# A change to a kernel

A Trainium2 kernel in raw Bass. Each change is traced through the code before it is run; then its result is given, and at the end why.

## The inputs

From the reference program:

~~~python
kernel_name = 'mk_macaron_d1_jaxref_r8_d97eaf'
_drawn_inputs = setup_inputs
def setup_inputs(seed: int=0):
    np.random.seed(seed)
    _w = jnp.asarray
    def _L0_attn_setup():
        import jax, jax.numpy as jnp
        import numpy as np
        HIDDEN = 128
        TILE = 128
        key = jax.random.key(seed)
        ks = jax.random.split(key, 9)
        B, S, D = (2, 512, HIDDEN)
        s = 1.0 / np.sqrt(D)
        return {'batch': jax.random.normal(ks[0], (B, S, D), jnp.float32), 'Wq': jax.random.normal(ks[1], (D, D), jnp.float32) * s, 'bq': jax.random.normal(ks[2], (D,), jnp.float32) * 0.01, 'Wk': jax.random.normal(ks[3], (D, D), jnp.float32) * s, 'bk': jax.random.normal(ks[4], (D,), jnp.float32) * 0.01, 'Wv': jax.random.normal(ks[5], (D, D), jnp.float32) * s, 'bv': jax.random.normal(ks[6], (D,), jnp.float32) * 0.01, 'Wo': jax.random.normal(ks[7], (D, D), jnp.float32) * s, 'bo': jax.random.normal(ks[8], (D,), jnp.float32) * 0.01}
    _L0_attn_in = _L0_attn_setup()
    def _L0_ffn_setup():
        import jax, jax.numpy as jnp
        import numpy as np
        TOP_K = 2
        E = 8
        D = 128
        F = 256
        B, S = (2, 128)
        key = jax.random.key(seed)
        ks = jax.random.split(key, 8)
        sc = 0.02
        return {'x_bsD': jax.random.normal(ks[0], (B, S, D), dtype=jnp.float32), 'router_DE': jax.random.normal(ks[1], (D, E), dtype=jnp.float32) * sc, 'w_in_shared_FD': jax.random.normal(ks[2], (F, D), dtype=jnp.float32) * sc, 'w_out_shared_DF': jax.random.normal(ks[3], (D, F), dtype=jnp.float32) * sc, 'w_swiglu_FD': jax.random.normal(ks[4], (F, D), dtype=jnp.float32) * sc, 'w_in_eDF': jax.random.normal(ks[5], (E, D, F), dtype=jnp.float32) * sc, 'w_swiglu_eDF': jax.random.normal(ks[6], (E, D, F), dtype=jnp.float32) * sc, 'w_out_eFD': jax.random.normal(ks[7], (E, F, D), dtype=jnp.float32) * sc}
    _L0_ffn_in = _L0_ffn_setup()
    _d = {'L0_attn_batch': _L0_attn_in['batch'], 'L0_attn_Wq': _L0_attn_in['Wq'], 'L0_attn_bq': _L0_attn_in['bq'], 'L0_attn_Wk': _L0_attn_in['Wk'], 'L0_attn_bk': _L0_attn_in['bk'], 'L0_attn_Wv': _L0_attn_in['Wv'], 'L0_attn_bv': _L0_attn_in['bv'], 'L0_attn_Wo': _L0_attn_in['Wo'], 'L0_attn_bo': _L0_attn_in['bo'], 'L0_ffn_router_DE': _L0_ffn_in['router_DE'], 'L0_ffn_w_in_shared_FD': _L0_ffn_in['w_in_shared_FD'], 'L0_ffn_w_out_shared_DF': _L0_ffn_in['w_out_shared_DF'], 'L0_ffn_w_swiglu_FD': _L0_ffn_in['w_swiglu_FD'], 'L0_ffn_w_in_eDF': _L0_ffn_in['w_in_eDF'], 'L0_ffn_w_swiglu_eDF': _L0_ffn_in['w_swiglu_eDF'], 'L0_ffn_w_out_eFD': _L0_ffn_in['w_out_eFD']}
    _x0 = _d['L0_attn_batch']
    _d['L0_attn_batch'] = jax.random.normal(jax.random.fold_in(jax.random.key(seed), 1), (16, 512, 128), dtype=_x0.dtype)
    del _x0
    return _d
def setup_inputs(seed=0):
    import zlib
    import numpy as np
    out = dict(_drawn_inputs(seed))
    spreads = {}
    factors = {'L0_attn_bq': 8.0,
     'L0_attn_bk': 8.0,
     'L0_attn_bv': 5.242,
     'L0_attn_bo': 5.433,
     'L0_ffn_router_DE': 8.0,
     'L0_ffn_w_in_shared_FD': 6.836,
     'L0_ffn_w_out_shared_DF': 6.76,
     'L0_ffn_w_swiglu_FD': 6.826,
     'L0_ffn_w_in_eDF': 8.0,
     'L0_ffn_w_swiglu_eDF': 8.0,
     'L0_ffn_w_out_eFD': 8.0}
    for name, (base, spread) in spreads.items():
        noise = np.random.default_rng([zlib.crc32(name.encode()), seed]).standard_normal(out[name].shape)
        drawn = base * np.exp(spread * noise) if base else spread * noise
        out[name] = jnp.asarray(drawn.astype(out[name].dtype))
    for name, factor in factors.items():
        out[name] = (out[name] * factor).astype(out[name].dtype)
    return out
~~~

## The kernel

This version passes the check below. Parts that the changes do not touch are left out, as marked.

~~~python
from contextlib import ExitStack
import concourse.bass as bass
from concourse import mybir
F32 = mybir.dt.float32
F32R = mybir.dt.float32r
BF16 = mybir.dt.bfloat16
I32 = mybir.dt.int32
U32 = mybir.dt.uint32
ACT = mybir.ActivationFunctionType
ALU = mybir.AluOpType
AXX = mybir.AxisListType.X
P = 128
BT = 4
TOPK = 2
EPS = 1e-5
ds = bass.ds
class Steps:
    def __init__(self, eng, sem, n=0):
        self.eng, self.sem, self.n = eng, sem, n
    def did(self, ins):
        ins.then_inc(self.sem, 1)
        self.n += 1
        return ins
    def mark(self):
        return self.sem, self.n
    def settle(self):
        self.eng.wait_ge(self.sem, self.n)
def macaron(nc, batch, wq, bq, wk, bk, wv, bv, wo, bo, router, w_in_sh, w_out_sh, w_sw_sh,
            w_in_e, w_sw_e, w_out_e, out):
    B, S, D = batch.shape
    E, _, F = w_in_e.shape
    N = B * S
    T = N // P
    NB = T // BT
    W = BT * P
    G = S // P
    FC = F // P
    assert D == P and S == W and FC == 2 and E == 8
    CAP = N + 2 * P
    SLOTS = 8
    XB = 10
    NT = TOPK * T // 2 + E - 1
    NW = -(-NT // SLOTS)
    NTAB = NW * SLOTS
    DUMMY = 8
    assert NTAB - TOPK * T // 2 <= DUMMY
    AT_DEST, AT_GATE = D, D + 1
    ROW = D + 2
    PADS = TOPK * N
    SCALE = float(D) ** -0.5
    SENT = BT * TOPK * 16
    RB = 4
# ... lines 53 to 58 stand in the diff
    LAST_OF = {hi - 1: g for g, (lo, hi) in enumerate(GROUPS)}
    FIRST_OF = {lo: g for g, (lo, hi) in enumerate(GROUPS)}
    x_t = batch.rearrange("b (j p) d -> p (b j) d", p=P)
    out_t = out.rearrange("b (j p) d -> p (b j) d", p=P)
    pairs = nc.dram_tensor("pairs", [E * CAP + DUMMY * 2 * P, ROW], F32).ap()
    results = nc.dram_tensor("results", [PADS + (E + DUMMY) * 2 * P, D], F32).ap()
    results_t = results[0:PADS, :].rearrange("(k t p) d -> p k t d", k=TOPK, p=P)
    with ExitStack() as ctx:
        def sb(name, shape, dt=F32, mem=ctx):
            return mem.enter_context(nc.sbuf_tensor(name, shape, dt))
        def sem(name):
            return ctx.enter_context(nc.semaphore(name))
        def sems(name, n):
            return [sem(f"{name}{i}") for i in range(n)]
        bank = [ctx.enter_context(nc.psum_tensor(f"bank{i}", [P, 512], F32)) for i in range(8)]
        X = sb("X", [P, T, D])
        XTR = sb("XTR", [P, N])
        WE = sb("WE", [P, E * 4 * F], F32R)
        WOE = sb("WOE", [P, E * FC * D])
        SHH = sb("SHH", [P, 2 * F], F32R)
        SHL = sb("SHL", [P, 2 * F], F32R)
        WOS = sb("WOS", [P, FC, D])
        WT = sb("WT", [P, 3, D])
        RT = sb("RT", [P, E])
        bq_s = sb("bq_s", [P, 1])
        bk_s = sb("bk_s", [P, 1])
        bias3 = sb("bias3", [3, 2, D], BF16)
        ident = sb("ident", [P, P])
        before = sb("before", [P, P], BF16)
        ones = sb("ones", [P, P], BF16)
        expert_no = sb("expert_no", [P, E])
        region = sb("region", [P, E])
        next_row = sb("next_row", [P, E])
# ... lines 92 to 97 stand in the diff
        places = sb("places", [1, SLOTS])
        upto = sb("upto", [1, E, E])
        tile_i = sb("tile_i", [1, NTAB], I32)
        expert_of = sb("expert_of", [1, NTAB])
        row_of = sb("row_of", [1, NTAB], I32)
        words_f = sb("words_f", [1, NW])
        words_of = sb("words_of", [1, NW], I32)
        tcnt = sb("tcnt", [1, 4, E])
        tcnt_i = sb("tcnt_i", [1, 2, E], I32)
        tee = sb("tee", [1, E, E])
        tot_t = sb("tot_t", [1, 3, NTAB])
        tbl_s = sb("tbl", [1, NTAB, E])
        SC = sb("SC", [P, BT, E])
        TOP = sb("TOP", [P, 2, BT, 8])
        TOPI = sb("TOPI", [P, BT, 8], U32)
        TNH = sb("TNH", [P, 2, BT, TOPK])
        HOT = sb("HOT", [P, BT, TOPK, E])
        HOTB = sb("HOTB", [P, BT + 2, E], BF16)
        CUMB = sb("CUMB", [P, BT, E], BF16)
        RANK = sb("RANK", [P, BT, E])
        PICK = sb("PICK", [P, BT, TOPK, E])
        POS = sb("POS", [P, RB, BT, TOPK], U32)
        vec = sem("vector_steps")
        act_s = sem("scalar_steps")
        pool_s = sem("pool_steps")
        k = dict((n, sem(n)) for n in (
            "router_loaded weights_loaded small_loaded bias_loaded prep_turned prep_split prep_folded prep_done consts "
            "table_done pads_known pads_written padded "
            "std1 stats1 normed xt_turned xt_copied xt_split scored topped gate_raw gated picked ranked "
            "rank_taken pay1 pay2 placed up0 up1 silu0 silu1 hid0 hid1 down shared_added xt_high weights_high "
            "half_added xs_scaled xs_turned xs_high xs_low e_weights e_up0 e_up1 e_silu e_hid e_down e_out "
            "summed a_added a_stats a_log a_rstd a_shift a_normed a_turned a_copied q_made k_made v_made "
            "q_ready k_ready v_ready weighed updated r_stats r_log r_rstd kept_split combined").split())
        x_loaded = sems("x_loaded", len(GROUPS))
        y_loaded = sems("y_loaded", 2)
# ... lines 133 to 138 stand in the diff
        s_made = sems("s_made", BT)
        m_ready = sems("m_ready", BT)
        probs_ready = sems("probs_ready", BT)
        scaled = sems("scaled", 2)
        p_turned = sems("p_turned", BT)
        p_copied = sems("p_copied", BT)
        av_made = sems("av_made", BT)
        def x_block(b):
            return X[:, BT * b:BT * b + BT, :]
        def x_tile(b, j):
            return X[:, BT * b + j:BT * b + j + 1, :]
        def chunk(ap, j):
            return ap[:, j * P:(j + 1) * P]
        block = ctx.enter_context(nc.Block())
        vec_at = [0]
        def pe_rank(pe, n, to):
            pe.wait_ge(k["picked"], n + 1)
            if n:
                pe.wait_ge(k["rank_taken"], n)
            pe.matmul(to[:, 64:64 + (BT + 1) * E], before[:, :], HOTB[:, 1:BT + 2, :].rearrange("p j e -> p (j e)"),
                      start=True, stop=False)
            pe.matmul(to[:, 64 + E:64 + (BT + 1) * E], ones[:, :], CUMB[:, :, :].rearrange("p j e -> p (j e)"),
                      start=False, stop=True).then_inc(k["ranked"], 1)
        def pe_turn(pe, n, pay, to):
            pe.wait_ge(k["normed"], n + 1)
            for j in range(BT):
                mm = pe.transpose(chunk(to, j), pay[:, 0, j, 0:D], ident[:, :])
            mm.then_inc(k["xt_turned"], 1)
        def pe_score(pe, n, xt):
            pe.wait_ge(k["xt_copied"], n + 1)
            if n:
                pe.wait_ge(k["topped"], n)
            for j in range(BT):
                mm = pe.matmul(bank[1][:, j * E:(j + 1) * E], chunk(xt, j), RT[:, :], start=True, stop=True)
            mm.then_inc(k["scored"], 1)
        def dve_top(dve, st, n):
            dve.wait_ge(k["scored"], n + 1)
            st.did(dve.tensor_copy(SC[:, :, :].rearrange("p j e -> p (j e)"), bank[1][:, 0:BT * E]))
            st.settle()
            for j in range(BT):
                ins = dve.max(TOP[:, n % 2, j, :], SC[:, j, :])
            ins.then_inc(k["topped"], 1)
        def dve_pick(dve, st, n):
            dve.wait_ge(k["topped"], n + 1)
            for j in range(BT):
                ins = dve.max_index(TOPI[:, j, :], TOP[:, n % 2, j, :], SC[:, j, :])
            st.did(ins)
            st.settle()
            st.did(dve.tensor_tensor(HOT[:, :, :, :],
                                     TOPI[:, :, 0:TOPK].unsqueeze(3).to_broadcast([P, BT, TOPK, E]),
                                     expert_no[:, :].unsqueeze(1).unsqueeze(1).to_broadcast([P, BT, TOPK, E]),
                                     ALU.is_equal))
            st.settle()
            st.did(dve.tensor_tensor(HOTB[:, 1:BT + 1, :], HOT[:, :, 0, :], HOT[:, :, 1, :], ALU.add))
            st.settle()
            st.did(dve.tensor_tensor(CUMB[:, :, :], HOTB[:, 1:BT + 1, :], HOTB[:, 0:BT, :], ALU.add))
            st.settle()
            dve.tensor_tensor(CUMB[:, 2:BT, :], CUMB[:, 2:BT, :], CUMB[:, 0:BT - 2, :], ALU.add).then_inc(k["picked"], 1)
        def dve_place(dve, st, n, buf, ranks):
            dve.wait_ge(k["ranked"], n + 1)
            st.did(dve.tensor_tensor(RANK[:, :, :], ranks[:, 64:64 + BT * E].rearrange("p (j e) -> p j e", e=E),
                                     next_row[:, :].unsqueeze(1).to_broadcast([P, BT, E]), ALU.add))
            st.settle()
            dve.tensor_tensor(next_row[:, :], ranks[:, 64 + BT * E:64 + (BT + 1) * E], next_row[:, :], ALU.add)\
                .then_inc(k["rank_taken"], 1)
            st.did(dve.tensor_tensor(PICK[:, :, :, :], HOT[:, :, :, :],
                                     RANK[:, :, :].unsqueeze(2).to_broadcast([P, BT, TOPK, E]), ALU.mult))
            st.settle()
            with nc.allow_low_precision(reason="row numbers: whole, below 2^24"):
                dve.tensor_reduce(POS[:, buf, :, :], PICK[:, :, :, :], AXX, ALU.add).then_inc(k["placed"], 1)
        def pool_scatter(pool, n, buf, pay, sent):
            pool.wait_ge(k["pay1"], n + 1)
            pool.wait_ge(k["gated"], n + 1)
            pool.wait_ge(k["placed"], n + 1)
            for j in range(BT):
                for c in range(TOPK):
                    pool.indirect_dma_start(pairs, bass.IndirectOffsetOnAxis(ap=POS[:, buf, j, c:c + 1], axis=0),
                                            pay[:, c, j, :], None).then_inc(sent, 16)
        def dve_table_ends(dve, st, ffn):
            dve.wait_ge(k["rank_taken"], NB * (ffn + 1))
# ... lines 219 to 228 left out
            st.did(dve.tensor_tensor(tee[:, :, :], upto[:, :, :], tiles.unsqueeze(1).to_broadcast([1, E, E]), ALU.mult))
# ... lines 230 to 239 left out
        def dve_table_rows(dve, st):
            tbl, tiles = tbl_s[:, :, :], tcnt[:, 1, :]
            ex, gone, row = tot_t[:, 0, :], tot_t[:, 1, :], tot_t[:, 2, :]
            st.did(dve.tensor_tensor(tbl, tbl, tiles.unsqueeze(1).to_broadcast([1, NTAB, E]), ALU.mult))
# ... lines 244 to 246 left out
            st.did(dve.tensor_tensor(expert_of[:, :].rearrange("a (r u) -> a r u", u=SLOTS),
                                     expert_of[:, :].rearrange("a (r u) -> a r u", u=SLOTS),
                                     places[:, :].unsqueeze(1).to_broadcast([1, NW, SLOTS]), ALU.mult))
            st.settle()
            st.did(dve.tensor_tensor(row, tile_no[:, :], gone, ALU.subtract))
            st.did(dve.tensor_scalar(ex, ex, float(CAP), None, ALU.mult))
            st.did(dve.tensor_reduce(words_f[:, :], expert_of[:, :].rearrange("a (r u) -> a r u", u=SLOTS), AXX, ALU.add))
            st.settle()
            st.did(dve.scalar_tensor_tensor(out=row_of[:, :], in0=row, scalar=float(2 * P), in1=ex,
                                            op0=ALU.mult, op1=ALU.add))
            st.did(dve.tensor_copy(words_of[:, :], words_f[:, :]))
            st.settle()
            dve.tensor_copy(next_row[:, :], region[:, :]).then_inc(k["table_done"], 1)
        def dve_table(dve, st, ffn):
            dve_table_ends(dve, st, ffn)
            dve_table_experts(dve, st)
            dve_table_rows(dve, st)
        def sp_pad(sp, ffn):
            sp.wait_ge(k["pads_known"], ffn + 1)
            sp.wait_ge(k["consts"], 2)
            pads = [sp.alloc_register(f"pad{ffn}_{e}") for e in range(E)]
            sp.reg_load(pads, pad_at[0:1, :])
            for e in range(E):
                row = sp.snap(pads[e], min_val=e * CAP, max_val=e * CAP + N)
                sp.dma_start(pairs[ds(row, 2 * P), :].rearrange("(h p) r -> p h r", p=P), pad_rows[:, 2 * e:2 * e + 2, :]).then_inc(k["padded"], 16)
            sp.wait_ge(k["padded"], 16 * E * (ffn + 1))
        with ExitStack() as mem:
# ... lines 274 to 279 left out
            stage = sb("stage", [P, E * 2 * F], mem=mem)
            wst = sb("wst", [P, 6, D], mem=mem)
            wqo = sb("wqo", [P, 4, D], mem=mem)
            SHT = sb("SHT", [P, 2 * F], mem=mem)
# ... lines 284 to 378 left out
            def _(act):
# ... lines 380 to 390 left out
                def copy(b):
# ... lines 392 to 394 left out
                    act.activation(XT1[:, b % RB, :], bank[0][:, :], ACT.Copy).then_inc(k["xt_copied"], 1)
                def high(b):
                    if b >= RB:
                        act.wait_ge(k["up1"], b - RB + 1)
                    act.activation(XTH[:, b % RB, :], bank[0][:, :], ACT.Copy).then_inc(k["xt_high"], 1)
                def gate(b):
                    act.wait_ge(k["topped"], b + 1)
                    act.activation(TNH[:, b % 2, :, :], TOP[:, b % 2, :, 0:TOPK], ACT.Tanh, scale=0.5)\
# ... lines 403 to 409 left out
                act.activation(bq_s[:, :], bq_s[:, :], ACT.Copy, scale=SCALE).then_inc(act_s, 1)
                for i in range(-2, NB):
                    if 0 <= i + 1 < NB:
                        high(i + 1)
# ... lines 414 to 425 left out
                    if i == 6:
                        act.wait_ge(k["weights_loaded"], 48)
                        act.activation(WE[:, :].rearrange("p (e h f) -> p e h f", e=E, h=2)[:, :, 0, :],
                                       stage[:, :].rearrange("p (e f) -> p e f", e=E), ACT.Copy).then_inc(k["weights_high"], 1)
            @block.vector
            def _(dve):
# ... lines 432 to 447 left out
                def norm(b):
# ... lines 449 to 452 left out
                    for j in range(BT):
                        t = BT * b + j
                        ins = dve.tensor_scalar(PAY[:, b % RB, 0, j:j + 1, 0:D], x_tile(b, j), MV[:, t, 0:1],
                                                RST[:, t:t + 1], ALU.subtract, ALU.mult)
                    ins.then_inc(k["normed"], 1)
                def gate(b):
# ... lines 459 to 461 left out
                    dve.tensor_scalar(PAY[:, b % RB, :, :, AT_GATE:AT_GATE + 1],
                                      TNH[:, b % 2, :, :].rearrange("p j c -> p c j").unsqueeze(3),
                                      0.5, 0.5, ALU.mult, ALU.add).then_inc(k["gated"], 1)
# ... lines 465 to 470 left out
                def product(b, c):
                    dve.wait_ge(k[f"silu{c}"], b + 1)
                    dve.tensor_tensor(HID[:, b % 3, c * W:(c + 1) * W], bank[3 + 2 * c][:, :], SSG[:, c, :], ALU.mult)\
                       .then_inc(k[f"hid{c}"], 1)
                def add(b):
                    dve.wait_ge(k["down"], b + 1)
                    dve.scalar_tensor_tensor(out=x_block(b), in0=bank[6][:, :].rearrange("p (j d) -> p j d", d=D),
                                             scalar=0.5, in1=x_block(b), op0=ALU.mult, op1=ALU.add)\
                       .then_inc(k["shared_added"], 1)
                def shared_weights():
# ... lines 481 to 484 left out
                    dve.tensor_copy(WOS[:, :, :].rearrange("p n d -> p (n d)"), bank[4][:, 0:F])
# ... lines 486 to 495 left out
                def bias_weights():
# ... lines 497 to 503 left out
                    st.did(dve.tensor_scalar(bias_mask[:, 0, :, :], bias_part[:, 0, :, :], ident[0:3, 0:1], None, ALU.mult))
                    st.settle()
                    st.did(dve.scalar_tensor_tensor(out=bias_mask[:, 1, :, :], in0=bias_part[:, 1, :, :],
                                                    scalar=ident[0:3, 1:2], in1=bias_mask[:, 0, :, :],
                                                    op0=ALU.mult, op1=ALU.add))
                    st.settle()
                    st.did(dve.scalar_tensor_tensor(out=bias3[:, :, :], in0=bias_part[:, 2, :, :],
                                                    scalar=ident[0:3, 2:3], in1=bias_mask[:, 1, :, :],
                                                    op0=ALU.mult, op1=ALU.add))
                    st.settle()
                def weights_low(part):
                    dve.wait_ge(k["weights_high"], 1)
                    two = slice(part * E // 4, (part + 1) * E // 4)
                    we = WE[:, :].rearrange("p (e h f) -> p e h f", e=E, h=2)[:, two, :, :]
# ... lines 518 to 556 left out
            def _(pe):
                def up(b, c):
# ... lines 559 to 566 left out
                    for g in range(2):
                        ps = bank[2 + 2 * c + g]
                        w = slice(g * F + c * P, g * F + (c + 1) * P)
# ... lines 570 to 624 left out
        def pe_shared(pe, lo, hi, KH, KL, HID):
            for i in range(lo - 1, hi):
                if i + 1 < hi:
                    b = i + 1
                    for c in range(FC):
                        pe.wait_ge(k["kept_split"], b - WOVEN + 1)
                        pe.wait_ge(k[f"hid{c}"], NB - WOVEN + b)
                        for g in range(2):
                            ps = bank[2 + 2 * c + g]
                            w = slice(g * F + c * P, g * F + (c + 1) * P)
# ... lines 635 to 647 left out
        def act_kept_high(act, b, lo, KH):
            act.wait_ge(k["xt_copied"], NB + b + 1)
            if b >= lo + 2:
                act.wait_ge(k["up1"], NB - WOVEN + b - 1)
            act.activation(KH[:, b % 2, :], XTR[:, W * b:W * (b + 1)], ACT.Copy).then_inc(k["xt_high"], 1)
        def act_shared(act, lo, hi, KH, SSG):
            for i in range(lo - 2, hi - 1):
                if lo + 2 <= i + 2 < hi:
                    act_kept_high(act, i + 2, lo, KH)
                if i + 1 >= lo:
                    for c in range(FC):
                        act.wait_ge(k[f"up{c}"], NB - WOVEN + i + 2)
                        act.activation(SSG[:, c, :], bank[2 + 2 * c][:, :], ACT.Silu).then_inc(k[f"silu{c}"], 1)
        def dve_shared_step(dve, i, lo, hi, KH, KL, SSG, HID):
            if lo <= i + 2 < hi:
                b = i + 2
                dve.wait_ge(k["xt_high"], NB - WOVEN + b + 1)
                dve.tensor_tensor(KL[:, b % 2, :], XTR[:, W * b:W * (b + 1)], KH[:, b % 2, :].bitcast(F32),
                                  ALU.subtract).then_inc(k["kept_split"], 1)
            if lo <= i + 1 < hi:
                b = i + 1
                for c in range(FC):
                    dve.wait_ge(k[f"silu{c}"], NB - WOVEN + b + 1)
                    dve.tensor_tensor(HID[:, b % 2, c * W:(c + 1) * W], bank[3 + 2 * c][:, :], SSG[:, c, :], ALU.mult)\
                       .then_inc(k[f"hid{c}"], 1)
            if lo <= i < hi:
                dve.wait_ge(k["down"], NB - WOVEN + i + 1)
                dve.scalar_tensor_tensor(out=x_block(i), in0=bank[6][:, :].rearrange("p (j d) -> p j d", d=D),
                                         scalar=0.5, in1=x_block(i), op0=ALU.mult, op1=ALU.add)\
                   .then_inc(k["shared_added"], 1)
        def experts(ffn):
            done = NT * ffn
            with ExitStack() as own:
                mem = ctx if ffn else own
                XS = sb(f"XS{ffn}", [P, XB, 2, ROW], mem=mem)
                YO = sb(f"YO{ffn}", [P, XB, 2, D], mem=mem)
                XG = sb(f"XG{ffn}", [P, 2, 2, D], mem=mem)
                XSH = sb(f"XSH{ffn}", [P, 2, 2 * P], F32R, mem=mem)
                XSL = sb(f"XSL{ffn}", [P, 2, 2 * P], F32R, mem=mem)
                WX = sb(f"WX{ffn}", [P, 2, 2, 2 * F], F32R, mem=mem)
                SG = sb(f"SG{ffn}", [P, 2, FC * 2 * P], mem=mem)
                HT = sb(f"HT{ffn}", [P, 2, FC * 2 * P], mem=mem)
                halves = 2 * WOVEN if ffn else 0
                ALL = NT + halves
                past = NT * ffn
                gap = NT / (halves + 1)
                tile_at, half_at = [], []
                for i in range(NT):
                    if len(half_at) < halves and i >= gap * (len(half_at) + 1):
                        half_at.append(len(tile_at))
                        tile_at.append(None)
                    tile_at.append(i)
                def is_half(n):
                    return tile_at[n] is None
                def halves_to(n):
                    return half_at.index(n) + 1
                def half_of(n):
                    return EARLY + half_at.index(n) // 2, half_at.index(n) % 2
                def half_x(n):
                    b, h = half_of(n)
                    return XTR[:, W * b + 2 * P * h:W * b + 2 * P * (h + 1)]
                def slot(i):
                    return (done + i) % XB
                def turns(i):
                    return (done + i) // XB
                class Numbers:
                    def __init__(self, eng, name):
                        self.eng = eng
                        self.words = [eng.alloc_register(f"{name}_word{ffn}_{i}") for i in range(2)]
                        self.numbers = [eng.alloc_register(f"{name}_expert{ffn}_{i}") for i in range(4)]
                    def load_word(self, r):
                        self.eng.reg_load(self.words[r % 2], words_of[0:1, r:r + 1])
                    def unpack(self, i):
                        n = self.numbers[i % 4]
                        self.eng.reg_alu(n, self.words[i // SLOTS % 2], 3 * (i % SLOTS), ALU.logical_shift_right)
                        self.eng.reg_alu(n, n, E - 1, ALU.bitwise_and)
                    def ahead(self, i):
                        if i % SLOTS == 0:
                            self.load_word(i // SLOTS)
                        self.unpack(i)
                    def expert(self, i):
# ... lines 729 to 746 stand in the diff
                        dve.tensor_tensor(XSL[:, n % 2, :], x, XSH[:, n % 2, :].bitcast(F32),
                                          ALU.subtract).then_inc(k["xs_low"], 1)
                    def half_add(n):
                        b, h = half_of(n)
                        dve.wait_ge(k["e_down"], past + n + 1)
                        half = X[:, BT * b + 2 * h:BT * b + 2 * h + 2, :]
# ... lines 753 to 774 stand in the diff
                        u = slot(i)
                        pool.wait_ge(k["e_out"], done + i + 1)
                        for j in range(2):
# ... lines 778 to 783 stand in the diff
                    sp.wait_ge(k["table_done"], ffn + 1)
                    for r in range(NW):
                        sp.reg_load(rows, row_of[0:1, r * SLOTS:(r + 1) * SLOTS])
                        if r == 0:
                            sp.wait_ge(k["shared_added"], NB + EARLY if ffn else NB)
                            sent = scattered2 if ffn else scattered1
                            for n, s in enumerate(sent):
                                sp.wait_ge(s, SENT * len(range(n, NB, len(sent))))
                        for u in range(min(SLOTS, NT - r * SLOTS)):
                            row = sp.snap(rows[u], min_val=0, max_val=E * CAP + (DUMMY - 1) * 2 * P)
                            i = r * SLOTS + u
                            if turns(i):
                                sp.wait_ge(y_sent[slot(i)], 32 * turns(i))
                            sp.dma_start(XS[:, slot(i), :, :], pairs[ds(row, 2 * P), :].rearrange("(j p) r -> p j r", p=P))\
                                .then_inc(xs_loaded[slot(i)], 16)
                @block.scalar
                def _(act):
# ... lines 801 to 843 stand in the diff
                    no = Numbers(pe, "pe")
                    def up(n):
                        hi, lo = XSH[:, n % 2, :], XSL[:, n % 2, :]
                        pe.wait_ge(k["xs_low"], past + n + 1)
                        if is_half(n):
                            wh, wl = SHH[:, :], SHL[:, :]
                        else:
                            pe.wait_ge(k["e_weights"], done + tile_at[n] + 1)
                            wh, wl = WX[:, n % 2, 0, :], WX[:, n % 2, 1, :]
                        for g in range(2):
                            for c in range(FC):
                                w = slice(g * F + c * P, g * F + (c + 1) * P)
                                ps = bank[2 + 2 * g + n % 2][:, c * 2 * P:(c + 1) * 2 * P]
                                pe.matmul(ps, wl[:, w], hi, start=True, stop=False)
                                pe.matmul(ps, wh[:, w], lo, start=False, stop=False)
                                mm = pe.matmul(ps, wh[:, w], hi, start=False, stop=True)
                            mm.then_inc(k[f"e_up{g}"], 1)
                    def turn(n):
                        i = tile_at[n]
                        pe.wait_ge(k["xs_scaled"], 2 * (done + i) + 2)
                        for j in range(2):
                            mm = pe.transpose(chunk(bank[i % 2], j), XG[:, i % 2, j, :], ident[:, :])
                        mm.then_inc(k["xs_turned"], 1)
                    def down(n):
                        e = None if is_half(n) else no.expert(tile_at[n])
                        pe.wait_ge(k["e_hid"], past + n + 1)
                        if n >= 2 and is_half(n - 2):
                            pe.wait_ge(k["half_added"], halves_to(n - 2))
                        elif n >= 2:
                            pe.wait_ge(k["e_out"], done + tile_at[n - 2] + 1)
                        for j in range(2):
                            for c in range(FC):
                                w = WOS[:, c, :] if is_half(n) else WOE[:, ds(e * FC * D + c * D, D)]
                                mm = pe.matmul(chunk(bank[6 + n % 2], j),
                                               HT[:, n % 2, (2 * c + j) * P:(2 * c + j + 1) * P],
                                               w, start=(c == 0), stop=(c == FC - 1))
                        mm.then_inc(k["e_down"], 1)
                    no.ahead(0)
                    for i in range(-2, ALL + 1):
                        if 0 <= i < ALL:
                            up(i)
                            if i + 1 < ALL and not is_half(i + 1):
                                no.ahead(tile_at[i + 1])
                        if i + 2 < ALL and not is_half(i + 2):
                            turn(i + 2)
                        if 0 <= i - 1 < ALL:
                            down(i - 1)
        experts(0)
        with ExitStack() as mem:
            PAY = sb("PAY2", [P, AB, TOPK, BT, ROW], mem=mem)
            Y2 = sb("Y2", [P, 2, TOPK, BT, D], mem=mem)
            AN = sb("AN", [P, 2, BT, D], mem=mem)
            AXT = sb("AXT", [P, 2, W], mem=mem)
            QT = sb("QT", [P, 2, W], mem=mem)
            KT = sb("KT", [P, 2, W], mem=mem)
            V = sb("V", [P, 2, G, D], mem=mem)
            PR = sb("PR", [P, 2, BT, W], mem=mem)
            PT = sb("PT", [P, 2, W], mem=mem)
            NM = sb("NM", [P, 2, BT, G], mem=mem)
            SUM = sb("SUM", [P, 2, BT, G], mem=mem)
            WR = sb("WR", [P, BT, G], mem=mem)
            WS = sb("WS", [P, BT, G], mem=mem)
            WN = sb("WN", [P, BT, 1], mem=mem)
            WG = sb("WG", [P, BT, G], mem=mem)
            SA = sb("SA", [P, BT, 6], mem=mem)
            MA = sb("MA", [P, 4, BT, 2], mem=mem)
            LA = sb("LA", [P, BT], mem=mem)
            RA = sb("RA", [P, 4, BT], mem=mem)
            NA = sb("NA", [P, 4, BT], mem=mem)
            SR = sb("SR", [P, BT, 6], mem=mem)
            MR = sb("MR", [P, 4, BT, 2], mem=mem)
            LR = sb("LR", [P, BT], mem=mem)
            RR = sb("RR", [P, 4, BT], mem=mem)
            GE = sb("GE", [P, 2, BT, TOPK], mem=mem)
            KH = sb("KHa", [P, EARLY, W], F32R, mem=mem)
            KL = sb("KLa", [P, EARLY, W], F32R, mem=mem)
            SSG = sb("SSGa", [P, FC, W], mem=mem)
# ... lines 921 to 923 left out
            def _(sp):
                for u, s in enumerate(y_sent):
# ... lines 926 to 975 left out
            def _(dve):
                st = Steps(dve, vec, vec_at[0])
                dve.wait_ge(k["table_done"], 1)
# ... lines 979 to 987 left out
                def shift(b):
                    dve.wait_ge(k["a_rstd"], b + 1)
                    dve.scalar_tensor_tensor(out=NA[:, b % 4, :], in0=MA[:, b % 4, :, 0], scalar=-1.0, in1=RA[:, b % 4, :],
                                             op0=ALU.mult, op1=ALU.mult).then_inc(k["a_shift"], 1)
# ... lines 992 to 995 left out
                def weigh(b):
# ... lines 997 to 1001 left out
                    st.did(dve.tensor_tensor(WS[:, :, :], WR[:, :, :], sm, ALU.mult))
# ... lines 1003 to 1005 left out
                    st.did(dve.scalar_tensor_tensor(out=WS[:, :, :], in0=WN[:, :, :].to_broadcast([P, BT, G]), scalar=1e-6,
                                                    in1=sm, op0=ALU.add, op1=ALU.mult))
                    st.settle()
                    dve.reciprocal(WG[:, :, :], WS[:, :, :]).then_inc(k["weighed"], 1)
                def scale(b, h):
# ... lines 1011 to 1013 left out
                    dve.tensor_tensor(e4, e4, w4.unsqueeze(2).to_broadcast([P, 2 * G, P]), ALU.mult)\
# ... lines 1015 to 1029 left out
                def norm(b):
# ... lines 1031 to 1033 left out
                    for j in range(BT):
                        ins = dve.scalar_tensor_tensor(out=PAY[:, b % AB, 0, j:j + 1, 0:D], in0=x_tile(b, j),
                                                       scalar=MR[:, b % 4, j, 0:1],
                                                       in1=RR[:, b % 4, j:j + 1].unsqueeze(2).to_broadcast([P, 1, D]),
                                                       op0=ALU.subtract, op1=ALU.mult)
# ... lines 1039 to 1055 left out
                def early_product(b, c):
                    dve.wait_ge(k[f"silu{c}"], NB + b + 1)
                    dve.tensor_tensor(HID[:, b % 2, c * W:(c + 1) * W], bank[EARLY_BANKS[c][1]][:, :], SSG[:, c, :],
                                      ALU.mult).then_inc(k[f"hid{c}"], 1)
                def early_add(b):
                    dve.wait_ge(k["down"], NB + b + 1)
                    dve.scalar_tensor_tensor(out=x_block(b), in0=bank[7][:, :].rearrange("p (j d) -> p j d", d=D),
                                             scalar=0.5, in1=x_block(b), op0=ALU.mult, op1=ALU.add)\
                       .then_inc(k["shared_added"], 1)
                for i in range(-3, NB + 3):
                    if 0 <= i + 3 < NB:
                        moments_a(i + 3)
                    if 0 <= i - 1 < NB:
                        weigh(i - 1)
                        scale(i - 1, 0)
# ... lines 1071 to 1080 left out
                    if 0 <= i - 1 < NB:
                        scale(i - 1, 1)
# ... lines 1083 to 1111 left out
            def _(act):
                act.preload_act_table_set("natural_log_exp_and_others")
                def deviation_a(b):
# ... lines 1115 to 1119 left out
                    act.activation(RA[:, b % 4, :], LA[:, :], ACT.Exp, scale=-0.5).then_inc(k["a_rstd"], 1)
                def normalise(b):
# ... lines 1122 to 1124 left out
                    for j in range(BT):
                        ins = act.activation(AN[:, b % 2, j, :], X[:, BT * b + j, :], ACT.Identity,
                                             bias=NA[:, b % 4, j:j + 1], scale=RA[:, b % 4, j:j + 1])
                    ins.then_inc(k["a_normed"], 1)
                def copy_turned(b):
# ... lines 1130 to 1132 left out
                    act.activation(AXT[:, b % 2, :], bank[0][:, :], ACT.Copy).then_inc(k["a_copied"], 1)
                def query(b):
# ... lines 1135 to 1137 left out
                    act.activation(QT[:, b % 2, :], bank[0][:, :], ACT.Identity, bias=bq_s[:, :], scale=SCALE)\
# ... lines 1139 to 1145 left out
                def value(b):
# ... lines 1147 to 1150 left out
                    act.activation(V[:, b % 2, :, :].rearrange("p g d -> p (g d)"), bank[3][:, :], ACT.Copy)\
# ... lines 1152 to 1161 left out
                def copy_probs(b, a):
# ... lines 1163 to 1165 left out
                    elif b:
                        act.wait_ge(av_made[a + 2], b)
                    act.activation(PT[:, a % 2, :], bank[6 + a % 2][:, :], ACT.Copy).then_inc(p_copied[a], 1)
                def deviation_r(b):
# ... lines 1170 to 1174 left out
                    act.activation(RR[:, b % 4, :], LR[:, :], ACT.Exp, scale=-0.5).then_inc(k["r_rstd"], 1)
                def copy_kept(b):
                    act.wait_ge(k["xt_turned"], NB + b + 1)
                    act.activation(XTR[:, W * b:W * (b + 1)], bank[3][:, :], ACT.Copy).then_inc(k["xt_copied"], 1)
                def gate(b):
# ... lines 1180 to 1182 left out
                    act.activation(GE[:, b % 2, :, :], TOP[:, b % 2, :, 0:TOPK], ACT.Exp, scale=-1.0)\
                       .then_inc(k["gate_raw"], 1)
                def early_high(b):
                    act.wait_ge(k["xt_copied"], NB + b + 1)
                    act.activation(KH[:, b, :], XTR[:, W * b:W * (b + 1)], ACT.Copy).then_inc(k["xt_high"], 1)
# ... lines 1188 to 1230 left out
            def _(pe):
# ... lines 1232 to 1242 left out
                def key(b):
                    pe.wait_ge(k["a_copied"], b + 1)
                    if b >= 4:
                        pe.wait_ge(k["xt_copied"], NB + b - 3)
                    elif b >= 2:
                        pe.wait_ge(k["v_ready"], b - 1)
                    elif b:
# ... lines 1250 to 1252 left out
                def value(b):
# ... lines 1254 to 1256 left out
                    else:
                        pe.wait_ge(k["xt_copied"], NB + b - 2)
# ... lines 1259 to 1264 left out
                def score(b, a):
# ... lines 1266 to 1269 left out
                    elif b:
# ... lines 1271 to 1273 left out
                def turn_probs(b, a):
# ... lines 1275 to 1277 left out
                    elif b:
# ... lines 1279 to 1294 left out
                def turn_kept(b):
                    if b + 2 < NB:
                        pe.wait_ge(k["v_ready"], b + 3)
                    else:
                        pe.wait_ge(k["xt_copied"], NB + b)
# ... lines 1300 to 1304 left out
                def early_up(b, c):
                    pe.wait_ge(k["kept_split"], b + 1)
                    pe.wait_ge(k[f"hid{c}"], NB + b)
                    for g in range(2):
                        ps = bank[EARLY_BANKS[c][g]]
                        w = slice(g * F + c * P, g * F + (c + 1) * P)
# ... lines 1311 to 1373 left out
        with ExitStack() as mem:
# ... lines 1375 to 1378 left out
            def _(sp):
                for u, s in enumerate(y_sent):
# ... lines 1381 to 1406 left out
            def _(dve):
                def results_added(b):
# ... lines 1409 to 1411 left out
                    elif b >= EARLY:
# ... lines 1413 to 1415 left out
                ahead = 0
                for i in range(LATE - 1, NB):
                    dve_shared_step(dve, i, LATE, NB, KH, KL, SSG, HID)
                    while ahead < NB and (ahead < LATE or ahead <= i) and (ahead < 3 * (i - LATE) or i == NB - 1):
                        results_added(ahead)
                        ahead += 1
# ... lines 1422 to 1439 left out
~~~

## The check

Each version is built for the chip and then run in the instruction-level simulator with its race detector on. The run must end, and the outputs must be finite and agree with the reference within bounds. A version can fail by a data race, a semaphore race, a deadlock, NaN or inf, wrong values, a read of memory that it has not written, or a refusal by the build. The simulator fills memory that was never written with NaN and refuses most reads of bytes that still belong to an earlier tile.

## Change 1, to the kernel above

~~~diff
--- before.py
+++ after.py
@@ -53,6 +53,7 @@
     AB = 3
     YBUFS = 4
     EARLY = 3
+    SPARE_W = 9 * P // 4
     WOVEN = 6
     LATE = EARLY + WOVEN
     GROUPS = [(0, 1), (1, 4), (4, 8), (8, 12), (12, 16)]
@@ -92,6 +93,7 @@
         dest = sb("dest", [P, TOPK, T], I32)
         pad_rows = sb("pad_rows", [P, 2 * E, ROW])
         pad_at = sb("pad_at", [1, E], I32)
+        SPARE = sb("SPARE", [P, SPARE_W])
         eps_c = sb("eps_c", [P, 1])
         ints = sb("ints", [P, E * 2], I32)
         tile_no = sb("tile_no", [1, NTAB])
@@ -133,6 +135,7 @@
         yf_loaded = sems("yf_loaded", YBUFS)
         scattered1 = sems("scattered1_", RB)
         scattered2 = sems("scattered2_", AB)
+        spare_set = sem("spare_set")
         xs_loaded = sems("xs_loaded", XB)
         y_sent = sems("y_sent", XB)
         stored = sems("stored", 2)
@@ -729,18 +732,27 @@
                         return self.eng.snap(self.numbers[i % 4], min_val=0, max_val=E - 1)
                 @block.vector
                 def _(dve):
-                    dve.wait_ge(k["table_done"], ffn + 1)
-                    no = Numbers(dve, "dve")
-                    def weights(n):
-                        i = tile_at[n]
-                        e = no.expert(i)
-                        dve.tensor_copy(WX[:, n % 2, :, :].rearrange("p h f -> p (h f)"),
-                                        WE[:, ds(e * 4 * F, 4 * F)]).then_inc(k["e_weights"], 1)
                     def product(n):
                         dve.wait_ge(k["e_silu"], past + n + 1)
                         dve.wait_ge(k["e_up1"], past + n + 1)
                         dve.tensor_tensor(HT[:, n % 2, :], bank[4 + n % 2][:, :], SG[:, n % 2, :], ALU.mult)\
                            .then_inc(k["e_hid"], 1)
+                    def high(n):
+                        if is_half(n):
+                            b, h = half_of(n)
+                            dve.wait_ge(k["xt_copied"], NB * ffn + b + 1)
+                            dve.tensor_copy(XSH[:, n % 2, :], half_x(n)).then_inc(k["xs_high"], 1)
+                        else:
+                            i = tile_at[n]
+                            dve.wait_ge(k["xs_turned"], done + i + 1)
+                            dve.tensor_copy(XSH[:, n % 2, :], bank[i % 2][:, 0:2 * P]).then_inc(k["xs_high"], 1)
+                    def send(n):
+                        i = tile_at[n]
+                        dve.wait_ge(k["e_down"], past + n + 1)
+                        if turns(i):
+                            dve.wait_ge(y_sent[slot(i)], 32 * turns(i))
+                        dve.tensor_scalar(YO[:, slot(i), :, :].rearrange("p j d -> p (j d)"), bank[6 + n % 2][:, 0:2 * D],
+                                          0.5, None, ALU.mult).then_inc(k["e_out"], 1)
                     def low(n):
                         dve.wait_ge(k["xs_high"], past + n + 1)
                         x = half_x(n) if is_half(n) else bank[tile_at[n] % 2][:, 0:2 * P]
@@ -753,22 +765,18 @@
                         dve.scalar_tensor_tensor(out=half, in0=bank[6 + n % 2][:, 0:2 * D].rearrange("p (j d) -> p j d", d=D),
                                                  scalar=0.5, in1=half, op0=ALU.mult, op1=ALU.add)\
                            .then_inc(k["half_added"], 1)
-                    no.ahead(0)
-                    dve.wait_ge(xs_loaded[slot(0)], 16 * (turns(0) + 1))
-                    weights(0)
-                    for i in range(-2, ALL):
-                        if 0 <= i:
+                    for i in range(-2, ALL + 1):
+                        if 0 <= i < ALL:
                             product(i)
-                        if i + 3 < ALL and not is_half(i + 3):
-                            no.ahead(tile_at[i + 3])
                         if i + 2 < ALL:
+                            high(i + 2)
                             low(i + 2)
-                            if i + 2 and not is_half(i + 2):
-                                weights(i + 2)
                         elif ffn and i == ALL - 2:
                             dve_shared_step(dve, LATE - 2, LATE, NB, KH, KL, None, None)
                         if 0 <= i - 1 and is_half(i - 1):
                             half_add(i - 1)
+                        elif 0 <= i - 1:
+                            send(i - 1)
                 @block.gpsimd
                 def _(pool):
                     for i in range(NT):
@@ -778,6 +786,10 @@
                             pool.indirect_dma_start(
                                 results, bass.IndirectOffsetOnAxis(ap=XS[:, u, j, AT_DEST:AT_DEST + 1].bitcast(U32), axis=0),
                                 YO[:, u, j, :], None).then_inc(y_sent[u], 16)
+                            writes = 2 * (done + i) + j
+                            if writes:
+                                pool.wait_ge(spare_set, writes)
+                            pool.memset(SPARE[:, :], 0.0).then_inc(spare_set, 1)
                 @block.sync
                 def _(sp):
                     rows = [sp.alloc_register(f"row{ffn}_{i}") for i in range(SLOTS)]
@@ -801,43 +813,35 @@
                     def scale(i, j):
                         if j == 0:
                             act.wait_ge(xs_loaded[slot(i)], 16 * (turns(i) + 1))
+                            if i >= 2:
+                                act.wait_ge(k["xs_turned"], done + i - 1)
                         act.activation(XG[:, i % 2, j, :], XS[:, slot(i), j, 0:D], ACT.Copy,
                                        scale=XS[:, slot(i), j, AT_GATE:AT_GATE + 1]).then_inc(k["xs_scaled"], 1)
-                    def high(n):
-                        if is_half(n):
-                            b, h = half_of(n)
-                            act.wait_ge(k["xt_copied"], NB * ffn + b + 1)
-                            if n >= 2:
-                                act.wait_ge(k["e_up1"], past + n - 1)
-                            act.activation(XSH[:, n % 2, :], half_x(n), ACT.Copy).then_inc(k["xs_high"], 1)
-                        else:
-                            i = tile_at[n]
-                            act.wait_ge(k["xs_turned"], done + i + 1)
-                            act.activation(XSH[:, n % 2, :], bank[i % 2][:, 0:2 * P], ACT.Copy).then_inc(k["xs_high"], 1)
-                    def send(n):
-                        i = tile_at[n]
-                        act.wait_ge(k["e_down"], past + n + 1)
-                        if turns(i):
-                            act.wait_ge(y_sent[slot(i)], 32 * turns(i))
-                        act.activation(YO[:, slot(i), :, :].rearrange("p j d -> p (j d)"), bank[6 + n % 2][:, 0:2 * D],
-                                       ACT.Copy, scale=0.5).then_inc(k["e_out"], 1)
+                    act.wait_ge(k["table_done"], ffn + 1)
+                    no = Numbers(act, "act")
+                    def weights(n):
+                        e = no.expert(tile_at[n])
+                        if n >= 2:
+                            act.wait_ge(k["e_up1"], past + n - 1)
+                        act.activation(WX[:, n % 2, :, :].rearrange("p h f -> p (h f)"), WE[:, ds(e * 4 * F, 4 * F)], ACT.Copy)\
+                           .then_inc(k["e_weights"], 1)
+                    no.ahead(0)
                     scale(0, 0)
                     scale(0, 1)
-                    for i in range(-2, ALL + 1):
+                    for i in range(-2, ALL):
                         if 0 <= i < ALL:
                             act.wait_ge(k["e_up0"], past + i + 1)
                             act.activation(SG[:, i % 2, :], bank[2 + i % 2][:, :], ACT.Silu).then_inc(k["e_silu"], 1)
                         gated = i + 3 < ALL and not is_half(i + 3)
                         if gated:
                             scale(tile_at[i + 3], 0)
-                        if i + 2 < ALL:
-                            high(i + 2)
-                        elif ffn and i < ALL:
+                        if i + 2 < ALL and not is_half(i + 2):
+                            weights(i + 2)
+                        elif ffn and i + 2 >= ALL:
                             act_kept_high(act, LATE + i + 2 - ALL, LATE, KH)
                         if gated:
+                            no.ahead(tile_at[i + 3])
                             scale(tile_at[i + 3], 1)
-                        if 0 <= i - 1 < ALL and not is_half(i - 1):
-                            send(i - 1)
                 @block.tensor
                 def _(pe):
                     pe.wait_ge(k["table_done"], ffn + 1)
~~~

### Trace

1. The hunks in order.
   - Constants: `SPARE_W = 9 * P // 4` = 288.
   - Buffers: `SPARE` [128, 288] F32 is added, 1152 bytes per partition, for the kernel's whole life.
   - Semaphores: `spare_set` is added.
   - Vector program of `experts`: it loses `weights`, its `Numbers`, the `table_done` wait and the first `xs_loaded` wait. It gains `high` (XSH, banks 0/1, `xs_high`) and `send` (YO, banks 6/7, `e_out`). The loop runs to `ALL + 1`.
   - GpSimd: each result scatter is followed by a memset of SPARE.
   - Scalar program: it loses `high` and `send`, and gains `table_done`, `Numbers`, `weights` (WX, `e_weights`) and an `xs_turned` wait in `scale`. The loop stops at `ALL`.

2. Sizes: N = 8192, T = 64, NT = 64 + 7 = 71, NW = 9, NTAB = 72. In the first pass ALL = 71. In the second halves = 12, ALL = 83, past = done = 71. One `nc.Block()` is entered for the whole kernel, so no barrier between phases is assumed below; reused memory needs semaphores.

3. Does XG get overwritten while PE still reads it? Scalar formerly waited for the turns inside `high`. Now `scale(i, 0)` waits `xs_turned >= done + i - 1`, which is tile i-2 turned, and `scale(i, 1)` follows on the same queue. For i = 2 in the first pass the value is 1, the turn of tile 0. For i = 0 and 1 the buffer is new. Closed by the added wait.

4. XSH: `high(i + 2)` writes XSH[i%2], last read by `up(i)`. The old half branch waited `e_up1`; that wait is gone. `product(i)`, just ahead on Vector, waits `e_up1 >= past + i + 1`, incremented by the last matmul of `up(i)`. Trip i = 0 is thus covered for n = 2, and n = 0, 1 have no earlier reader of this buffer. The same wait covers XSL in `low`. `low` reads XSH just written by its own engine, and the Trainium skill's Vector engine page says the DRAIN does not make that safe; `dve.wait_ge(k["xs_high"], past + n + 1)` is still there and supplies the semaphore.

5. Banks 0/1: PE `turn(n)` of tile t overwrites what `high` and `low` of tile t-2 read. In PE's trip i, `up(i)` waits `xs_low >= past + i + 1` before `turn(i + 2)`. Tile t-2 sits at position i or earlier, halves included, and `low` follows a wait for `high`. Closed.

6. WX: `weights(n)` waits `e_up1 >= past + n - 1`, so `up(n-2)` has finished with WX[n%2]. For n = 2 the value is past + 1. PE's `up` waits `e_weights >= done + tile + 1`; halves raise no `e_weights`, so tile counting holds.
   The removed `xs_loaded[slot(0)]` wait guarded the first write of WX over an earlier phase's bytes. `scale(0, 0)` now precedes `weights(0)` on Scalar and waits the same value. SP issues that load only after `table_done`, `shared_added` and the scatter counts. Scalar also waits `table_done` itself, so Vector's table work precedes the new writer. The attention tail of Vector is in left-out lines, so that part rests on the printed counts.

7. Expert numbers on Scalar: `no.ahead(0)` precedes trip -2, where `weights(0)` runs, then `no.ahead(tile_at[1])`. Trip -1 uses tile 1 and prepares tile 2. Trip i uses position i+2, prepared in trip i-1 as position (i-1)+3. A half needs none. At tile 8, `load_word(1)` goes to the other word register, and tile 7 already has its number in `numbers[3]`. Tile 70 uses word 8, inside NW = 9. `words_of` comes from Vector before `table_done`. Its rewrite in the second table follows `e_weights` through PE, e_out, `y_sent` and the attention phase.

8. SG: Scalar writes SG[i%2] while `product(i-2)` may still read it. The old `send(i-2)` on Scalar gave order by `e_down`. Now Scalar waits `e_up0(i)`. PE issues `up(i)` after trip i-1, in which `down(i-2)` waited `e_hid >= past + i - 1`, the completion of `product(i-2)`. Closed, and the same wait protects banks 2 to 5 from `up(i)`.

9. HT: `product(i)` overwrites what `down(i-2)` read. Scalar's `send` used to order it through `e_silu`. Vector trip i-1 now holds `send(i-2)` or `half_add(i-2)`, each waiting `e_down >= past + i - 1`. Closed by program order after that wait.

10. YO and banks 6/7: `send` keeps the `y_sent >= 32 * turns(i)` wait. `down(n)` waits `e_out` or `half_added` for n-2. GpSimd's scatter waits `e_out >= done + i + 1`. Last trips: i = ALL-1 sends or adds ALL-2, and i = ALL sends ALL-1. The halves come before a tile in `tile_at`, so position ALL-1 is a tile; all 71 `e_out` increments occur. XS slot reuse by SP still follows `y_sent`, which follows the tile's `scale` through turn, up and down.

11. Is there a waiting cycle? Middle trip i:
    - PE `up(i)` needs `low(i)` from Vector trip i-2 and `weights(i)` from Scalar trip i-2.
    - Scalar's silu needs `up(i)`; its `scale` of position i+3 needs a turn from PE trip i-1 or earlier; `weights(i+2)` needs `up(i)`.
    - Vector's `high(i+2)` needs `turn(i+2)`, issued after `up(i)` with its scaling from Scalar trip i-1.
    - PE `down(i-1)` needs `product(i-1)` and the send of i-3, done in Vector trip i-2.
    - Vector's `send(i-1)` comes last and needs `down(i-1)`, which waits nothing later.
    
    No edge points forward. At i = -1, `scale(2, 0)` waits turn 0 from PE trip -2.

12. Second-pass tail: `act_kept_high` runs for trips ALL-2 and ALL-1, b = 9 and 10, as before; for a half the `elif` is false because i+2 < ALL. Vector's shared step in trip ALL-2 waits `xt_high` from Scalar's trip ALL-2, which has no later Vector need. In the last phase, PE's shared downs on bank 6 need `hid` from Vector, after `send(82)` on that in-order queue. Banks 2 to 5 are free since `down(82)` waited `e_hid`.

13. After the first pass its buffers are reused. SP waits on `y_sent`; the final scatters follow `e_out` of tile 70, hence the last product, downs, WX writes and silu. The attention load and its consumers then stand behind that chain; the first Vector writes there are in left-out lines.

14. SPARE: memset number w waits `spare_set >= w`, with w = 2*(done+i)+j. Between passes w continues 141, 142, up to 283. Each write waits for the previous one, and w = 0 needs none. Nothing reads SPARE, and the GpSimd memset target is SBUF. This costs time only. The scatter's XS and YO operands are untouched.

15. Space: the growth is 1152 bytes per partition. Several phase allocations (HID among them) are left out, so the peak cannot be formed.

16. Legality and values: Vector `tensor_copy` and `tensor_scalar` read one PSUM input and write SBUF. Scalar Copy reads WE and writes WX, both F32R, unit scale; its fp32 path preserves values. XSH is now rounded to F32R by Vector, as XSL already is. Even a rounding difference would be taken up by `low`, which subtracts the stored high. Multiplying by 0.5 is exact on either engine.

17. Every order lost with the moved blocks has another carrier. The riskiest new accesses are Scalar's write of SG without its old `send` wait, closed by PE's `e_hid` wait before `up(i)`, and the first WX write, closed by `scale(0, 0)`. Remaining risk lies in unseen phase edges and in space. The forecast is a pass.

Verdict before the run: it passes the check (chance of passing: 87 in 100).

### Result

The version passed the check. It also gave the right result on a Trainium2 chip.

## Why change 1 passed

A near version failed with a data race:

~~~text
RaceCondition: Single-core race (core 0)
WRITE(XG0) without proper synchronization with prior op READ(XG0) which is PE instruction #492, but this WRITE is only synchronized with PE instructions through #491.
Prior Instruction I-5992 :  PE Matmult wait:S[xs_scaled]>=2 out=[dt.float32@bank0_set:[[512, 128], [1, 128]]] in=[dt.float32@ident_set:[[128, 128], [1, 128]], dt.float32@XG0_set:[[512, 128], [1, 128]]] start_tensor_calc=True stop_tensor_calc=True is_transpose=True tile_size=(128, 128) tile_position=(0, 0) 
[cut]
~~~

From that version to this one:

~~~diff
--- before.py
+++ after.py
@@ -814,4 +814,6 @@
                         if j == 0:
                             act.wait_ge(xs_loaded[slot(i)], 16 * (turns(i) + 1))
+                            if i >= 2:
+                                act.wait_ge(k["xs_turned"], done + i - 1)
                         act.activation(XG[:, i % 2, j, :], XS[:, slot(i), j, 0:D], ACT.Copy,
                                        scale=XS[:, slot(i), j, AT_GATE:AT_GATE + 1]).then_inc(k["xs_scaled"], 1)
~~~

The place where this change could most easily break is `XG`. `scale(i, j)` writes `XG[:, i % 2, j, :]`, which PE's `turn` reads for tile i-2. Before the change Scalar's own `high` waited `xs_turned` for each tile, and `scale` stood behind it on the same queue. The change moves `high` to Vector, so that order leaves Scalar with it. What Scalar still waits on does not replace it at the start of a pass: `scale(2, 0)` stands in trip -1, before any silu has waited `e_up0`, and `weights(0)` ahead of it waits on nothing from PE. In trip 0 and later the silu's wait on `e_up0` for `up(i)` comes after the turn that `scale` needs, since PE issues that turn earlier on its queue.

The added `act.wait_ge(k["xs_turned"], done + i - 1)` keeps it right. `turn` increments `xs_turned` on its last transpose, so the count done + i - 1 means that tile i-2 is fully turned.

The near version differs only in lacking that wait. Its message names WRITE(XG0) against the read by PE instruction #492, a transpose out of `XG0` into `bank0` that waits `xs_scaled` >= 2, which fits `2 * (done + i) + 2` for tile 0. The write is ordered only through #491. The write is likely the `scale` of tile 2, first half, issued in trip -1 with no wait on any turn. The rule, that a reused buffer's writer must be ordered after its last reader on another engine, comes from the code and the message.

The trace in hindsight. The forecast was right. Step 3 decided it: it found the lost wait and closed it with the added one, the pair in the message. Step 10 holds too: the loop appends a half only just before it appends `i`, so position 82 is a tile. No count is wrong: 71, 83 and memset waits up to 283 recount. Steps 6 and 13 rested partly on left-out lines at the phase edges, and step 15 left space open. The pass settles these for the build and simulator; the reported chip run gave the right result too.

To carry over. When work that carried a wait moves from one engine's queue to another, list every later write on the old queue that the wait protected, such as a double buffer read by PE, and check that each still stands behind a wait, its own or another that covers the same reader, with the right count.
